# A change to a kernel

A Trainium2 kernel in raw Bass. Each change is traced through the code before it is run; then its result is given, and at the end why.

## The inputs

From the reference program:

~~~python
kernel_name = 'mk_xattn_ffn_d2_seqx_r4_fa2ed1'
~~~

The reference program's inputs, by name, type and shape:

~~~text
x: float32 [4, 1024, 256]
ctx_768: float32 [4, 77, 192]
mask_BxS2_bk0: bool [4, 77]
mask_BxS2_bf1: bool [4, 77]
L0_xattn_ln_x_g: float32 [192]
L0_xattn_ln_x_b: float32 [192]
L0_xattn_ln_l_g: float32 [256]
L0_xattn_ln_l_b: float32 [256]
L0_xattn_qn_g: float32 [64]
L0_xattn_kn_g: float32 [64]
L0_xattn_Wq: float32 [256, 256]
L0_xattn_Wkv: float32 [512, 192]
L0_xattn_Wlkv: float32 [512, 256]
L0_xattn_Wo: float32 [256, 256]
L0_xattn_bo: float32 [256]
L0_ffn_router_w: float32 [8, 256]
L0_ffn_w1: float32 [8, 1024, 256]
L0_ffn_b1: float32 [8, 1024]
L0_ffn_w2: float32 [8, 256, 1024]
L0_ffn_b2: float32 [8, 256]
L1_xattn_Wq: float32 [256, 256]
L1_xattn_Wk: float32 [192, 256]
L1_xattn_Wv: float32 [192, 256]
L1_xattn_Wo: float32 [256, 256]
L1_ffn_gate_w: float32 [256, 8]
L1_ffn_w1: float32 [8, 256, 512]
L1_ffn_w2: float32 [8, 256, 512]
L1_ffn_w3: float32 [8, 512, 256]
~~~

## The kernel

This version passes the check below. Parts that the changes do not touch are left out, as marked.

~~~python
from contextlib import ExitStack
import concourse.bass as bass
from concourse import mybir
F32 = mybir.dt.float32
F16 = mybir.dt.float16
I32 = mybir.dt.int32
U32 = mybir.dt.uint32
U8 = mybir.dt.uint8
ALU = mybir.AluOpType
ACT = mybir.ActivationFunctionType
AX = mybir.AxisListType
P = 128
B = 4
S = 1024
T = B * S // P
TB = S // P
D = 256
DC = 192
M = 77
MP = 80
# ... lines 21 to 23 left out
H0, HD0 = 4, 64
# ... lines 25 to 35 left out
    def sb(self, name, shape, dt=F32):
        return self.stack.enter_context(self.nc.sbuf_tensor(name, shape, dt))
    def ps(self, name, shape, dt=F32):
        return self.stack.enter_context(self.nc.psum_tensor(name, shape, dt))
    def sem(self, name):
        handle = self.nc.alloc_semaphore(name=name)
        self.own.append(handle)
        return handle
# ... lines 44 to 51 left out
    g.ident = mem.sb("ident", [P, P])
    g.ident16 = mem.sb("ident16", [P, P], F16)
    g.ones = mem.sb("ones", [P, P])
    g.neghalf = mem.sb("neghalf", [P, 64])
    g.stats = mem.sb("stats", [P, T, 6])
    g.mean = mem.sb("mean", [P, T])
    g.rstd = mem.sb("rstd", [P, T])
    g.gain = mem.sb("gain", [P, HD0])
    g.shift = mem.sb("shift", [P, B + 1])
# ... lines 61 to 71 left out
    g.x_home = mem.sem("x_home")
    g.w_home = [mem.sem(f"w_home{i}") for i in range(2)]
def attention0_inputs(nc, g, a):
    with ExitStack() as st:
# ... lines 76 to 78 left out
        stats = m.sb("stats_c", [M, B, 6])
        mv = m.sb("mv_c", [M, B, 2])
        ve = m.sb("ve_c", [M, B])
        rstd = m.sb("rstd_c", [M, B])
        lnT = m.sb("lnT_c", [P, 2, B, M])
# ... lines 84 to 86 left out
        sq = m.sb("sq_c", [M, B, D])
# ... lines 88 to 107 left out
        t_done, ev, kv_done, sq_done = m.sem("c_t_done"), m.sem("c_ev"), m.sem("c_kv"), m.sem("c_sq")
        x_step, ld_next = m.sem("c_x"), m.sem("ld_next")
        hi_done, kt_done, kt_ev = m.sem("c_hi"), m.sem("c_ktd"), m.sem("c_ktev")
# ... lines 111 to 130 left out
        def _(act):
# ... lines 132 to 150 left out
            act.activation(lnT[:, 0], tr[:, 2, 0:B * M].rearrange("p (b m) -> p b m", b=B), ACT.Identity,
                           bias=bx[:, 0:1], scale=gx[:, 0:1]).then_inc(ev, 1)
# ... lines 153 to 197 left out
        def _(dve):
# ... lines 199 to 219 left out
            dve.tensor_scalar(g.bias1[:], mask1[:], 1.0, -MASKED, ALU.subtract, ALU.mult).then_inc(k1_step, 1)
            for b in range(B - 1):
                token_rows(b)
            dve.wait_ge(sq_done, 1)
            dve.tensor_reduce(ss[:], sq[:].rearrange("p b (h d) -> p (b h) d", d=HD0), AX.X,
                              ALU.add).then_inc(v_step, 1)
            dve.wait_ge(v_step, 14)
            dve.tensor_scalar(ss[:], ss[:], 1.0 / HD0, RMS_EPS ** 2, ALU.mult, ALU.max).then_inc(v_step, 1)
# ... lines 228 to 231 left out
            dve.wait_ge(sq_done, 2)
# ... lines 233 to 241 left out
            dve.tensor_scalar(g.shift[:, B:B + 1], gabs[:], -float(HD0), None, ALU.mult).then_inc(v_step, 1)
            dve.tensor_scalar(g.shift[0:M, 0:B], mask[:], 1.0, -MASKED, ALU.subtract, ALU.mult).then_inc(v_step, 1)
            dve.wait_ge(v_step, 20)
            dve.tensor_scalar(g.shift[0:M, 0:B], g.shift[0:M, 0:B], g.shift[0:M, B:B + 1], None,
                              ALU.add).then_inc(v_step, 1)
            dve.wait_ge(hi_done, 1)
            dve.tensor_tensor(khl[:, 1], kn[:], khl[:, 0], ALU.subtract).then_inc(v_step, 1)
# ... lines 249 to 261 left out
        def _(pe):
            def keep_going(n):
                for _ in range(n):
                    pe.matmul(kv[:, 0, :], g.ident16[:, 0:M], g.blank[:].bitcast(F16).rearrange("p c d -> p (c d)")[:, 0:2 * D],
# ... lines 266 to 270 left out
            def turn(src, k0):
                for b in range(B):
                    pe.transpose(tr[:, k0, b * M:(b + 1) * M], src[:, b, 0:P], g.ident[0:M, 0:M])
                    last = pe.transpose(tr[0:DC - P, k0 + 1, b * M:(b + 1) * M], src[:, b, P:DC],
                                        g.ident[0:M, 0:M])
# ... lines 276 to 283 left out
            for b in range(B):
                pe.matmul(kv[:, b, :], lnT[:, 0, b, :], wkv[:, 0, :], start=True, stop=False)
                last = pe.matmul(kv[:, b, :], lnT[0:DC - P, 1, b, :], wkv[0:DC - P, 1, :], start=False, stop=True)
# ... lines 287 to 299 left out
            pe.wait_ge(hi_done, 1)
            pe.wait_ge(v_step, 22)
            t16 = tr[:].bitcast(F16)
            for n in range(2):
                for h in range(2 * B):
                    last = pe.transpose(t16[:, n, h * MP:h * MP + M],
                                        khl[:, n, 2 * h:2 * h + 2, :].rearrange("p o d -> p (o d)"), g.ident16[0:M, 0:M])
            last.then_inc(kt_done, 1)
def summarise(dve, g, run, t0, t1, twice):
    seen = 7 * (run - 1)
    tmp, ve = g.stat_tmp[:, :, t0:t1], g.stat_ve[:, t0:t1]
    stats, steps = g.stats[:, t0:t1, :], g.stat_steps
    dve.tensor_tensor(tmp[:, 0, :], stats[:, :, 1], stats[:, :, 4], ALU.add).then_inc(steps, 1)
    dve.tensor_tensor(tmp[:, 1, :], stats[:, :, 1], stats[:, :, 4], ALU.subtract).then_inc(steps, 1)
    dve.tensor_tensor(tmp[:, 2, :], stats[:, :, 2], stats[:, :, 5], ALU.add).then_inc(steps, 1)
    dve.wait_ge(steps, seen + 3)
    dve.tensor_scalar(g.mean[:, t0:t1], tmp[:, 0, :], 0.5, None, ALU.mult).then_inc(steps, 1)
    dve.tensor_tensor(tmp[:, 3, :], tmp[:, 1, :], tmp[:, 1, :], ALU.mult).then_inc(steps, 1)
    dve.wait_ge(steps, seen + 5)
    dve.scalar_tensor_tensor(tmp[:, 0, :], tmp[:, 3, :], D / 4, tmp[:, 2, :], ALU.mult, ALU.add).then_inc(steps, 1)
    dve.wait_ge(steps, seen + 6)
    grow, eps = (1.0 + LN_EPS, LN_EPS ** 2) if twice else (1.0, LN_EPS)
    dve.tensor_scalar(ve, tmp[:, 0, :], grow / D, eps, ALU.mult, ALU.add).then_inc(steps, 1)
def roots(pool, g, run, t0, t1):
    pool.wait_ge(g.stat_steps, 7 * run)
    pool.tensor_tensor(g.rstd[:, t0:t1], g.stat_ve[:, t0:t1], g.neghalf[:, t0:t1], ALU.pow).then_inc(g.stat_roots, 1)
def attention0(nc, g, a):
    HALF = S // 2
# ... lines 328 to 334 stand in the diff
        lnT = m.sb("lnT0", [P, 2, 2, P])
        w, gl, bl, bo, wo = g.wqkv, g.gl, g.bl, g.bo, g.wo
        sq = m.sb("sq0", [P, 2, 2 * D])
        ss = m.sb("ss0", [P, 2, 2 * H0])
# ... lines 339 to 379 stand in the diff
            for spare, done in zip(g.spare, w_kept):
                sp.dma_start(spare.rearrange("(c p) d -> p c d", p=P), g.blank[:]).then_inc(done, 16)
            sp.dma_start(g.zrows[B * S:B * S + SPARE, :].rearrange("(c p) d -> p c d", p=P), g.blank[:].bitcast(F16)
                         ).then_inc(g.cleared, 16)
            for home, made in zip(g.second, (g.k1, g.v1, g.bias1)):
                sp.dma_start(home, made[:]).then_inc(second_kept, 16)
            for i, gate in enumerate((a["routerT"], a["gate"])):
                sp.dma_start(g.gw[:, i], gate.rearrange("(k p) e -> p k e", p=P)).then_inc(g.cleared, 16)
            def fetch(j):
                src, first = g.pieces[0][j % EACH]
                fetched = src(j // EACH)
                sp.dma_start(raw[:, j % 2:j % 2 + 1, :].rearrange("p o (k n) -> p (o k) n", k=fetched.shape[1]), fetched
                             ).then_inc(w_ld[j % 2], 16)
            def keep(j):
                first = g.pieces[0][j % EACH][1]
                sp.wait_ge(w_lo, j + 1)
# ... lines 396 to 401 stand in the diff
            fetch(1)
            for j in range(TB * B):
# ... lines 404 to 641 stand in the diff
                pool.wait_ge(ss_done, 2 * t + 2)
                pool.tensor_tensor(rn[:, i, :], ss[:, i, :], g.neghalf[:, 0:2 * H0], ALU.pow).then_inc(rn_done, 1)
# ... lines 644 to 733 stand in the diff
    eng.wait_ge(g.consts, 4)
C = 2
BLOCKS = (2 * B * S + E * (P - 1)) // P
PAIRS = (2 * B * S // P - E) // C
NT = PAIRS + BLOCKS - C * PAIRS
PIECE = 1024
SPARE = C * P
# ... lines 741 to 743 left out
LAST = (B - 1) * TB
def bring_home(eng, g, layer, e):
    if e > 0:
        eng.wait_ge(g.w_home[layer], 32 * e)
    first = 0
    for home in g.homes:
        n = home.shape[3]
        eng.dma_start(home[:, :, e, :], g.parts[layer][:, :, e, first:first + n]).then_inc(g.w_home[layer], 16)
        first += n
def route(nc, g, layer):
    R = 4
# ... lines 755 to 757 left out
    with ExitStack() as st:
# ... lines 759 to 761 left out
        parts = g.x[:].bitcast(F16)
# ... lines 763 to 770 left out
        after, ecol, odd_col = m.sb(nm("after"), [P, NT, E]), m.sb(nm("ecol"), [P, NT]), m.sb(nm("odd_col"), [P, NT])
# ... lines 772 to 790 left out
        z_done, hi_done, lo_done = m.sem(nm("z_")), m.sem(nm("hi")), m.sem(nm("lo"))
# ... lines 792 to 796 left out
        apart_done, lane_act, lane_dve, same_done, block_done, inv_done = (
# ... lines 798 to 801 left out
        def _(sp):
# ... lines 803 to 812 left out
            sp.wait_ge(g.x_home, 16 * B * (layer + 1))
# ... lines 814 to 827 left out
        def _(pe):
            def turn(t):
                pe.wait_ge(z_done, t + 1)
# ... lines 831 to 863 left out
        def _(act):
# ... lines 865 to 873 left out
            def exponentials(b):
                ts = slice(b * TB, (b + 1) * TB)
                act.wait_ge(shifted, b + 1)
                act.activation(ex[:, ts, :], l2[:, ts, :], ACT.Exp).then_inc(ex_done, 1)
                act.activation(e1[:, ts], sm[:, ts], ACT.Exp).then_inc(ex_done, 1)
# ... lines 879 to 886 left out
            for n in range(0, SETS, 2):
                if n:
                    act.wait_ge(lane_act, n // 2)
                for w in range(WAYS):
                    c = n * WAYS + w
                    last = act.activation(apart[:, w, :], lanes[:], ACT.Abs,
                                          bias=lane[:].rearrange("p k t -> p (k t)")[:, c:c + 1])
# ... lines 894 to 903 left out
        def _(dve):
            def center(t):
                if t >= R:
                    dve.wait_ge(t_done, t - R + 1)
                dve.tensor_scalar(z[:, t % R, :], g.x[:, t, :], g.mean[:, t:t + 1], g.rstd[:, t:t + 1],
                                  ALU.subtract, ALU.mult).then_inc(z_done, 1)
# ... lines 910 to 1034 left out
def experts(nc, g, a, layer):
    F = F0 if layer == 0 else F1
    NF = F // P
# ... lines 1038 to 1055 left out
    def out_of(i, c):
        return 1 if single[i] else c
    def out_free(i, c):
        return next((blocks[j] + d + 1 for j in reversed(range(i)) for d in range(cols[j]) if out_of(j, d) == out_of(i, c)), 0)
    with ExitStack() as st:
# ... lines 1061 to 1067 left out
        hl = m.sb(nm("hl"), [P, 2, NF, C * P], F16)
# ... lines 1069 to 1074 left out
        py = [m.ps(nm(f"pyt{i}"), [P, 2, D]) for i in range(C)]
# ... lines 1076 to 1082 left out
        if layer == 0:
            raw = flat[:, 0:2 * PIECE].rearrange("p (s n) -> p s n", s=2)
            split = flat[:, 2 * PIECE:4 * PIECE].bitcast(F16).rearrange("p (s o n) -> p s o n", s=2, o=2)
            w_ld, w_kept = ([m.sem(f"x_{n}{i}") for i in range(2)] for n in ("w_ld", "w_kept"))
            w_hi, w_lo = m.sem("x_w_hi"), m.sem("x_w_lo")
        g_done = m.sem_if(layer == 1, nm("gd"))
        up_done, act_done = m.sem(nm("up")), m.sem(nm("act"))
        hi_done, lo_done, dn_done, yev = m.sem(nm("hid")), m.sem(nm("lod")), m.sem(nm("dn")), m.sem(nm("yev"))
# ... lines 1091 to 1143 left out
        def _(pool):
            def gather(i):
                if i >= 2:
                    pool.wait_ge(t_done, i - 1)
                for c in range(cols[i]):
                    at = bass.IndirectOffsetOnAxis(ap=g.slot_token[:, column[i] + c:column[i] + c + 1], axis=0)
                    pool.indirect_dma_start(zt[:, i % 2, c, :], None, g.zrows, at).then_inc(ld[i % 2], 16)
            def add_rows(i):
# ... lines 1152 to 1154 left out
                for c in range(cols[i]):
                    pool.wait_ge(yev, blocks[i] + c + 1)
                    at = bass.IndirectOffsetOnAxis(ap=g.slot_token[:, column[i] + c:column[i] + c + 1], axis=0)
# ... lines 1158 to 1238 left out
        def _(act):
            def weight_high(j):
                act.wait_ge(w_ld[j % 2], 16 * (j // 2 + 1))
                act.wait_ge(w_kept[j % 2], 16 * (j // 2 + 1))
                act.mul(split[:, j % 2, 0, :], raw[:, j % 2, :], WS).then_inc(w_hi, 1)
# ... lines 1244 to 1255 left out
            def high(i, q):
                n = len(units(i)) // cols[i] * blocks[i] + q
                act.wait_ge(g_done if layer else act_done, n + 1)
                if q == 0 and finished(i):
                    act.wait_ge(dn_done, finished(i))
                act.copy(hh[:, i % 2, per[i] * q:per[i] * q + per[i], 0:cols[i] * P],
                         parted(hidden(gt if layer else h32, n), i)).then_inc(hi_done, 1)
# ... lines 1263 to 1275 left out
            def weight_low(j):
                dve.wait_ge(w_hi, j + 1)
                dve.scalar_tensor_tensor(split[:, j % 2, 1, :], raw[:, j % 2, :], WS, split[:, j % 2, 0, :],
                                         ALU.mult, ALU.subtract).then_inc(w_lo, 1)
# ... lines 1280 to 1292 left out
            def low(i, q):
                n = len(units(i)) // cols[i] * blocks[i] + q
                if q == 0 and finished(i):
                    dve.wait_ge(dn_done, finished(i))
                dve.wait_ge(hi_done, n + 1)
                own = (slice(None), i % 2, slice(per[i] * q, per[i] * q + per[i]), slice(0, cols[i] * P))
                dve.tensor_tensor(hl[own], parted(hidden(gt if layer else h32, n), i), hh[own], ALU.subtract
                                  ).then_inc(lo_done, 1)
# ... lines 1301 to 1339 left out
def attention1(nc, g, a, at):
    R = 4
    LAG = 4
    SLOT = 4
    C = 4
# ... lines 1345 to 1348 left out
        zT = m.sb("zT1", [P, 2, P])
        qT = m.sb("qT1", [P, 2, P])
# ... lines 1351 to 1355 left out
        oT = m.sb("oT1", [P, 2, P])
        v = m.sb("vcur", [M, H1, 32])
        keys = m.sb("kcur", [P, 2, 2, M])
        stats = m.sb("stats1", [P, R, 6])
        mv = m.sb("mv1", [P, R, 2])
        ve = m.sb("ve1", [P, R])
        rstd = m.sb("rstd1", [P, R])
# ... lines 1363 to 1366 left out
        z_done, t_done, zT_ev, q_done, q_ev = (m.sem("b_" + n) for n in ("z", "t", "zTev", "q", "qev"))
        s_done, add_done, max_done, sub_done, e_done = (m.sem("b_" + n) for n in ("s", "add", "max", "sub", "e"))
        sum_done, r_done, n_done = (m.sem("b_" + n) for n in ("sum", "r", "n"))
        pt_done, pt_ev, v_done, o_done, o_ev, y_done, x_done, st_done = (
            m.sem("b_" + n) for n in ("pt", "ptev", "v", "o", "oev", "y", "x", "st"))
# ... lines 1372 to 1519 left out
            def body(base, b0, c, live):
                if c == SUMMARY:
                    roots(pool, g, 4, 0, LAST)
                if live(c + 1):
                    i = (c + 1) % R
                    pool.wait_ge(ve_done, base + c + 2)
                    pool.tensor_tensor(rstd[:, i:i + 1], ve[:, i:i + 1], g.neghalf[:, 0:1], ALU.pow).then_inc(root_done, 1)
                d = c - LAG
                if live(c - 3):
                    i = (c - 3) % SLOT
                    pool.wait_ge(r_done, base + c - 2)
                    pool.tensor_tensor(s[:, i], s[:, i], per_key(rs[:, i, :]), ALU.mult).then_inc(n_done, 1)
                if live(c - 1):
                    i = (c - 1) % SLOT
                    pool.wait_ge(max_done, base + c)
                    pool.tensor_tensor(s[:, i], s[:, i], per_key(mx[:, i, :]), ALU.subtract).then_inc(sub_done, 1)
# ... lines 1536 to 1538 left out
            def center(base, c):
                t = base + c
                if c > 1:
                    dve.wait_ge(t_done, t - 1)
                i = c % R
                dve.wait_ge(root_done, t + 1)
                dve.tensor_scalar(z[:, c % 2:c % 2 + 1, :], g.x[:, bass.ds(t, 1), :], mv[:, i, 0:1],
                                  rstd[:, i:i + 1], ALU.subtract, ALU.mult).then_inc(z_done, 1)
# ... lines 1547 to 1633 left out
    g.rows = [nc.dram_tensor("token_rows", [B * S + SPARE, D], F32, kind="Internal").ap(), out]
# ... lines 1635 to 1653 left out
            g.kctx = m.sb("kctx", [P, 2, 2 * B, MP], F16)
            g.vctx = m.sb("vctx", [M, B, D])
# ... lines 1656 to 1658 left out
            g.bl = m.sb("bl", [P, 2])
# ... lines 1660 to 1702 left out
~~~

## The check

Each version is built for the chip and then run in the instruction-level simulator with its race detector on. The run must end, and the outputs must be finite and agree with the reference within bounds. A version can fail by a data race, a semaphore race, a deadlock, NaN or inf, wrong values, a read of memory that it has not written, or a refusal by the build. The simulator fills memory that was never written with NaN and refuses most reads of bytes that still belong to an earlier tile.

## Change 1, to the kernel above

~~~diff
--- before.py
+++ after.py
@@ -328,7 +328,14 @@
     KT = TB + 1
     UNITS = 4
     STEPS = UNITS * KT
+    SLOTS = STEPS // 2
     EACH = TB * B // E
+    KEYS = S + MP
+    pieces_head = {3: 0, 6: 1}
+    BESIDE = (1, 2, 4, 7, 8, 11, 12, 14, 15)
+    pieces_at = {(b, j): 2 + len(BESIDE) * b + i for b in range(B - 1) for i, j in enumerate(BESIDE)}
+    pieces_at.update({(B - 1, j): TB * B - 3 + i for i, j in enumerate((5, 9, 13))})
+    ROWS_AFTER = 4
     with ExitStack() as st:
         m = Mem(nc, st)
         z = m.sb("z0", [P, 2, D])
@@ -339,41 +346,79 @@
         rn = m.sb("rn0", [P, 2, 2 * H0])
         qk = m.sb("qk0", [P, 2, 2 * H0, HD0])
         hl = m.sb("hl0", [P, 2, 2, 2 * H0, HD0], F16)
-        qT = m.sb("qT", [P, 2, 2, S], F16)
-        kT = m.sb("kT", [P, 2, 2, S + MP], F16)
-        v = m.sb("v0", [P, KT, D])
+        turned = m.sb("turned", [P, 2, 2, 2, 2, KEYS], F16)
+        v = m.sb("v0", [P, 2, KT, D])
         pr = m.sb("probs", [P, 4, 2, HALF])
         acc = m.sb("acc", [P, 2, 2, HALF])
+        raw_o = m.sb("raw_o", [P, 2, HALF])
         oT = m.sb("oT0", [P, 2, HALF])
         rden = m.sb("rden", [P, 2, HALF])
-        cshift = m.sb("cshift", [M, 1])
+        cshift = m.sb("cshift", [M, B])
         raw = m.sb("w_raw0", [P, 2, PIECE])
         split = m.sb("w_split0", [P, 2, 2, PIECE], F16)
         lo = m.ps("lower_banks", [P, 4, 512])
         mid = m.ps("middle_banks", [P, 2, 512])
         hi = m.ps("upper_banks", [P, 2, 512])
-        zT = lo[:, 0, 0:2 * P].rearrange("p (k t) -> p k t", k=2)
-        pqk = [lo[:, 1 + i, :] for i in range(3)]
-        pv = [mid[:, i, 0:D] for i in range(2)]
-        t3 = hi[:].bitcast(F16).rearrange("p a (h t) -> p a h t", t=P)[:, :, 0:4, :].rearrange("p a (f n) t -> p a f n t", f=2)
         sc = lo[:].rearrange("p (s j) q -> p s j q", s=2)
-        po = [mid[:, i, :] for i in range(2)]
-        pden = hi[:, 0, :]
+        po = mid[:, 0, :]
+        t3 = [hi[:].bitcast(F16)[:, i, :].rearrange("p (h t) -> p h t", t=P) for i in range(2)]
+        zT_turn = hi[:, 0, 0:2 * P].rearrange("p (k t) -> p k t", k=2)
+        pden = hi[:, 1, :]
         py = hi[:, 1, :].rearrange("p (c d) -> p c d", c=2)
-        def y_bank(i):
-            return py if i < 3 else pden.rearrange("p (c d) -> p c d", c=2)
+        spare_py = hi[:, 0, :].rearrange("p (c d) -> p c d", c=2)
+        def zT_of(t):
+            return lo[:, 0, 0:2 * P].rearrange("p (k t) -> p k t", k=2) if t < TB else zT_turn
+        def qk_bank(t):
+            return lo[:, 1 + t % 3, :] if t < TB else mid[:, 1, :]
+        def v_bank(t):
+            return mid[:, t % 2, 0:D] if t < TB else hi[:, 1, 0:D]
+        def parts_bank(t):
+            return t3[t % 2] if t < TB else t3[0]
+        def y_bank(x):
+            return spare_py if x == UNITS * B - 1 else py
+        def queries(b, part, pair):
+            return turned[:, b % 2, 0, part, pair, :]
+        def keys(b, part, pair):
+            return turned[:, b % 2, 1, part, pair, :]
         z_done, t1_done, e1_done, mm_done = m.sem("l_z"), m.sem("l_t1"), m.sem("l_e1"), m.sem("l_mm")
         sq_done, v_ev, ss_done, rn_done, qk_done = m.sem("l_sq"), m.sem("l_v"), m.sem("l_ss"), m.sem("l_rn"), m.sem("l_qk")
         hi_done, lo_done, t3_done, e3_done = m.sem("l_hi"), m.sem("l_lo"), m.sem("l_t3"), m.sem("l_e3")
         n_done, bo_done, vc_done = m.sem("l_n"), m.sem("l_bo"), m.sem("l_vc")
         s_done, e_done, pv_done = m.sem("a_s"), m.sem("a_e"), m.sem("a_pv")
         acc_done, den_done, r_done, inv_done = m.sem("a_acc"), m.sem("a_den"), m.sem("a_r"), m.sem("a_inv")
+        ou_done = m.sem("a_ou")
         o_done, y_done, x_done, st_done = m.sem("a_o"), m.sem("a_y"), m.sem("a_x"), m.sem("a_st")
         w_ld, w_kept = ([m.sem(f"a_{n}{i}") for i in range(2)] for n in ("w_ld", "w_kept"))
         w_hi, w_lo = m.sem("a_w_hi"), m.sem("a_w_lo")
         second_kept = m.sem("a_second")
         recycle(nc, g, m)
         block = st.enter_context(nc.Block())
+        def rows(k):
+            return P if k < TB else M
+        LAG = 4
+        def pipeline(stages):
+            for s in range(-1, TB + LAG):
+                for stage, lag, start in stages:
+                    if start <= s - lag < TB:
+                        stage(s - lag)
+        def turned_at(b, j):
+            return b < B - 1 and j % 2 == 0 and j // 2 < TB
+        def projected_at(b, j):
+            return b < B - 1 and j % 2 == 1 and 0 < j < 2 * TB
+        def parted_at(b, j):
+            return b < B - 1 and j % 2 == 1 and 0 <= (j - 3) // 2 < TB
+        DEN_AT = {0: -1, 6: 0, 10: 1, 16: 2}
+        OUT_AT = {2: -2, 4: -1, 12: 0, 14: 1}
+        def den_of(b, j):
+            u = UNITS * b + DEN_AT[j] if j in DEN_AT else -1
+            return u if u >= 0 else None
+        def out_of(b, j):
+            x = UNITS * b + OUT_AT[j] if j in OUT_AT else -1
+            return x if x >= 0 else None
+        def units_before(b, j):
+            return UNITS * b - 1 + sum(at < j for at in DEN_AT)
+        def outputs_before(b, j):
+            return UNITS * b - 2 + sum(at < j for at in OUT_AT)
         @block.sync
         def _(sp):
             sp.wait_ge(g.marked, 1)
@@ -396,6 +441,8 @@
                 sp.dma_start(g.parts[0][:, :, j // EACH, first:first + PIECE], split[:, j % 2]).then_inc(w_kept[j % 2], 16)
             def x_rows(b):
                 sp.wait_ge(x_done, UNITS * (b + 1))
+                if b > 0:
+                    sp.wait_ge(g.x_home, 16 * b)
                 sp.dma_start(g.rows[0][b * S:(b + 1) * S, :].rearrange("(t p) d -> p t d", p=P),
                              g.x[:, b * TB:(b + 1) * TB, :]).then_inc(g.x_home, 16)
             fetch(0)
@@ -404,238 +451,237 @@
                 keep(j)
                 if j + 2 < TB * B:
                     fetch(j + 2)
-                if j >= TB and j % TB == 1:
-                    x_rows(j // TB - 1)
+                b, at = divmod(j - 2, len(BESIDE))
+                if 1 <= b < B - 1 and at == ROWS_AFTER:
+                    x_rows(b - 1)
+                if j == TB * B - 2:
+                    x_rows(B - 2)
             x_rows(B - 1)
             sp.wait_ge(g.cleared, 48)
             sp.wait_ge(second_kept, 48)
             for i in range(2):
                 sp.wait_ge(w_kept[i], 16 * (TB * B // 2 + 1))
-        def rows(k):
-            return P if k < TB else M
-        LAG = 4
-        def pipeline(stages):
-            for s in range(-1, TB + LAG):
-                for stage, lag, start in stages:
-                    if start <= s - lag < TB:
-                        stage(s - lag)
-        def batches(eng, body):
-            with eng.Fori(0, B - 1) as b:
-                body(b, True)
-            body(B - 1, False)
         @block.tensor
         def _(pe):
-            def turn_z(first, l):
-                t, i = first + l, l % 2
+            def turn_z(t):
                 pe.wait_ge(z_done, t + 1)
-                if l >= 1:
+                if 1 <= t < TB:
                     pe.wait_ge(e1_done, t)
+                if t >= TB:
+                    pe.wait_ge(e3_done, t if t % TB == 0 else t - 1)
                 for k in range(2):
-                    last = pe.transpose(zT[:, k, :], z[:, i, k * P:(k + 1) * P], g.ident[:])
+                    last = pe.transpose(zT_of(t)[:, k, :], z[:, t % 2, k * P:(k + 1) * P], g.ident[:])
                 last.then_inc(t1_done, 1)
-            def project(first, l):
-                t, i = first + l, l % 2
-                if l >= 3:
+            def project(t):
+                pe.wait_ge(e1_done, t + 1)
+                if 3 <= t < TB:
                     pe.wait_ge(qk_done, t - 2)
                     pe.wait_ge(sq_done, t - 2)
-                if l >= 2:
+                if 2 <= t < TB:
                     pe.wait_ge(v_ev, t - 1)
-                pe.wait_ge(e1_done, t + 1)
+                if t >= TB:
+                    pe.wait_ge(qk_done, t)
+                    pe.wait_ge(sq_done, t)
+                    pe.wait_ge(v_ev, t)
                 for k in range(2):
-                    pe.matmul(pqk[l % 3], lnT[:, i, k, :], w[:, k, 0:2 * D], start=(k == 0), stop=(k == 1))
+                    pe.matmul(qk_bank(t), lnT[:, t % 2, k, :], w[:, k, 0:2 * D], start=(k == 0), stop=(k == 1))
                 for k in range(2):
-                    last = pe.matmul(pv[i], lnT[:, i, k, :], w[:, k, 2 * D:], start=(k == 0), stop=(k == 1))
+                    last = pe.matmul(v_bank(t), lnT[:, t % 2, k, :], w[:, k, 2 * D:], start=(k == 0), stop=(k == 1))
                 last.then_inc(mm_done, 1)
-            def turn_parts(first, l):
-                t, i = first + l, l % 2
+            def turn_parts(t):
                 pe.wait_ge(hi_done, t + 1)
                 pe.wait_ge(lo_done, t + 1)
-                if l >= 1:
-                    pe.wait_ge(e3_done, 2 * t)
+                if 2 <= t < TB:
+                    pe.wait_ge(e3_done, t - 1)
+                if t >= TB:
+                    pe.wait_ge(e1_done, t + 1 if t % TB == TB - 1 else t + 2)
                 for what in range(2):
                     for part in range(2):
                         for pair in range(2):
                             h = what * H0 + 2 * pair
-                            last = pe.transpose(t3[:, what, part, pair, :],
-                                                hl[:, i, part, h:h + 2, :].rearrange("p o d -> p (o d)"), g.ident16[:])
+                            last = pe.transpose(parts_bank(t)[:, 4 * what + 2 * part + pair, :],
+                                                hl[:, t % 2, part, h:h + 2, :].rearrange("p o d -> p (o d)"), g.ident16[:])
                 last.then_inc(t3_done, 1)
-            def scores(b, n):
-                u, k = divmod(n, KT)
+            def scores(n):
+                b, s = divmod(n, STEPS)
+                u, k = divmod(s, KT)
                 half, pair = divmod(u, 2)
                 if n >= 2:
-                    pe.wait_ge(e_done, STEPS * b + n - 1)
+                    pe.wait_ge(e_done, n - 1)
                 else:
-                    pe.wait_ge(e1_done, TB * b + TB)
-                    pe.wait_ge(qk_done, TB * b + TB - 1 + n)
-                if n < TB:
-                    pe.wait_ge(e3_done, 2 * TB * b + 2 * max(n + 1, TB // 2))
-                if n == TB:
+                    pe.wait_ge(e1_done, TB)
+                    pe.wait_ge(qk_done, TB - 1 + n)
+                if s < TB:
+                    pe.wait_ge(e3_done, TB * b + max(s + 1, TB // 2))
+                if s == TB:
                     pe.wait_ge(vc_done, 3 * b + 3)
                 for product, (kp, qp) in enumerate(((0, 0), (0, 1), (1, 0))):
                     for j in range(2):
                         dims = slice(j * HD0, (j + 1) * HD0)
-                        last = pe.matmul(sc[0:rows(k), n % 2, j, :], kT[dims, kp, pair, k * P:k * P + rows(k)],
-                                         qT[dims, qp, pair, half * HALF:(half + 1) * HALF],
+                        last = pe.matmul(sc[0:rows(k), n % 2, j, :], keys(b, kp, pair)[dims, k * P:k * P + rows(k)],
+                                         queries(b, qp, pair)[dims, half * HALF:(half + 1) * HALF],
                                          start=(product == 0), stop=(product == 2))
                 last.then_inc(s_done, 1)
-            def values(b, n):
-                u, k = divmod(n, KT)
+            def values(n):
+                b, s = divmod(n, STEPS)
+                u, k = divmod(s, KT)
                 pair = u % 2
-                pe.wait_ge(e_done, STEPS * b + n + 1)
-                if k == 0 and u >= 2:
-                    pe.wait_ge(o_done, UNITS * b + u - 1)
+                pe.wait_ge(e_done, n + 1)
+                if n == 0:
+                    pe.wait_ge(v_ev, TB)
+                if k == 0 and n > 0:
+                    pe.wait_ge(ou_done, UNITS * b + u)
                 for j in range(2):
                     h = 2 * pair + j
-                    last = pe.matmul(po[u % 2][j * HD0:(j + 1) * HD0, :], v[0:rows(k), k, h * HD0:(h + 1) * HD0],
+                    last = pe.matmul(po[j * HD0:(j + 1) * HD0, :], v[0:rows(k), b % 2, k, h * HD0:(h + 1) * HD0],
                                      pr[0:rows(k), n % 4, j, :], start=(k == 0), stop=(k == KT - 1))
                 last.then_inc(pv_done, 1)
-            def denominators(b, u):
-                pe.wait_ge(acc_done, TB * (UNITS * b + u + 1))
+            def denominators(u, tile, added):
+                pe.wait_ge(acc_done, TB * (u + 1))
+                pe.wait_ge(v_ev, tile)
                 if u > 0:
-                    pe.wait_ge(r_done, UNITS * b + u)
+                    pe.wait_ge(r_done, u)
+                if added > 0:
+                    pe.wait_ge(x_done, added)
                 for j in range(2):
                     last = pe.matmul(pden[j * HD0:(j + 1) * HD0, :], g.ones[:, 0:HD0], acc[:, u % 2, j, :],
                                      start=True, stop=True)
                 last.then_inc(den_done, 1)
-            def output(b, half):
-                pe.wait_ge(o_done, UNITS * b + 2 * half + 2)
-                for r in range(2):
-                    i = 2 * half + r
-                    if 0 < i < 3:
-                        pe.wait_ge(x_done, UNITS * b + i)
-                    for c in range(2):
-                        tok = (2 * r + c) * P
-                        for pair in range(2):
-                            last = pe.matmul(y_bank(i)[:, c, :], oT[:, pair, tok:tok + P], wo[:, pair, :],
-                                             start=(pair == 0), stop=(pair == 1))
-                    last.then_inc(y_done, 1)
-            def body(b, more):
-                first = b * TB
-                pipeline([(lambda l: turn_z(first, l), 0, 2), (lambda l: project(first, l), 1, 2),
-                          (lambda l: turn_parts(first, l), 4, 0), (lambda l: l >= TB - 2 and scores(b, l - TB + 2), 3, 0)])
-                for n in range(STEPS):
-                    if n % 2 == 0:
-                        if n:
-                            scores(b, n + 1)
-                        if n + 2 < STEPS:
-                            scores(b, n + 2)
-                    values(b, n)
-                    u, k = divmod(n, KT)
-                    if u > 0 and k == 1:
-                        denominators(b, u - 1)
-                    if u == 2 and k == 6:
-                        output(b, 0)
-                if more:
-                    turn_z(first + TB, 0)
-                denominators(b, UNITS - 1)
-                if more:
-                    turn_z(first + TB, 1)
-                    pe.wait_ge(o_done, UNITS * b + UNITS - 1)
-                    project(first + TB, 0)
-                output(b, 1)
-                if more:
-                    project(first + TB, 1)
-                pe.wait_ge(x_done, UNITS * b + UNITS)
-            turn_z(0, 0)
-            turn_z(0, 1)
-            project(0, 0)
-            project(0, 1)
-            batches(pe, body)
+            def output(x, tile, inverted):
+                pe.wait_ge(o_done, 2 * (x // 2) + 2)
+                pe.wait_ge(v_ev, tile)
+                pe.wait_ge(r_done, inverted)
+                if 0 < x < UNITS * B - 1:
+                    pe.wait_ge(x_done, x)
+                for c in range(2):
+                    tok = (2 * (x % 2) + c) * P
+                    for pair in range(2):
+                        last = pe.matmul(y_bank(x)[:, c, :], oT[:, pair, tok:tok + P], wo[:, pair, :],
+                                         start=(pair == 0), stop=(pair == 1))
+                last.then_inc(y_done, 1)
+            def between(b, j):
+                tile = min(TB * (b + 1) + j // 2, TB * B)
+                if turned_at(b, j):
+                    turn_z(tile)
+                if den_of(b, j) is not None:
+                    denominators(den_of(b, j), tile, outputs_before(b, j))
+                if out_of(b, j) is not None:
+                    output(out_of(b, j), tile, units_before(b, j))
+                if projected_at(b, j):
+                    if units_before(b, j) > 0:
+                        pe.wait_ge(r_done, units_before(b, j))
+                    if outputs_before(b, j) > 0:
+                        pe.wait_ge(x_done, outputs_before(b, j))
+                    project(tile)
+                if parted_at(b, j):
+                    turn_parts(TB * (b + 1) + (j - 3) // 2)
+            turn_z(0)
+            turn_z(1)
+            project(0)
+            project(1)
+            pipeline([(turn_z, 0, 2), (project, 1, 2), (turn_parts, 4, 0),
+                      (lambda l: l >= TB - 2 and scores(l - TB + 2), 3, 0)])
+            for b in range(B):
+                for j in range(SLOTS):
+                    n = STEPS * b + 2 * j
+                    if n:
+                        scores(n + 1)
+                    if n + 2 < STEPS * B:
+                        scores(n + 2)
+                    values(n)
+                    between(b, j)
+                    values(n + 1)
+            denominators(UNITS * B - 1, TB * B, UNITS * B - 2)
+            output(UNITS * B - 2, TB * B, UNITS * B)
+            output(UNITS * B - 1, TB * B, UNITS * B)
+            pe.wait_ge(x_done, UNITS * B)
         @block.scalar
         def _(act):
-            def gain_and_shift(first, l):
-                t, i = first + l, l % 2
+            def gain_and_shift(t):
                 act.wait_ge(t1_done, t + 1)
-                if l >= 2:
+                if t >= 2:
                     act.wait_ge(mm_done, t - 1)
                 for k in range(2):
-                    last = act.activation(lnT[:, i, k, :], zT[:, k, :], ACT.Identity, bias=bl[:, k:k + 1],
+                    last = act.activation(lnT[:, t % 2, k, :], zT_of(t)[:, k, :], ACT.Identity, bias=bl[:, k:k + 1],
                                           scale=gl[:, k:k + 1])
                 last.then_inc(e1_done, 1)
-            def squares(first, l):
-                t, i = first + l, l % 2
+            def squares(t):
                 act.wait_ge(mm_done, t + 1)
-                if l >= 2:
+                if t >= 2:
                     act.wait_ge(ss_done, 2 * t - 2)
-                act.activation(sq[:, i, :], pqk[l % 3], ACT.Square).then_inc(sq_done, 1)
-                act.copy(v[:, l, :], pv[i]).then_inc(v_ev, 1)
-            def high(first, l):
-                t, i = first + l, l % 2
+                act.activation(sq[:, t % 2, :], qk_bank(t), ACT.Square).then_inc(sq_done, 1)
+                act.copy(v[:, t // TB % 2, t % TB, :], v_bank(t)).then_inc(v_ev, 1)
+            def high(t):
                 act.wait_ge(n_done, t + 1)
-                if l >= 2:
+                if t >= 2:
                     act.wait_ge(t3_done, t - 1)
-                act.copy(hl[:, i, 0], qk[:, i]).then_inc(hi_done, 1)
-            def parts_out(first, l):
-                act.wait_ge(t3_done, first + l + 1)
-                act.copy(qT[:, :, :, l * P:(l + 1) * P], t3[:, 0]).then_inc(e3_done, 1)
-                act.copy(kT[:, :, :, l * P:(l + 1) * P], t3[:, 1]).then_inc(e3_done, 1)
-            def weight_high(b, q):
-                act.wait_ge(w_ld[q % 2], 16 * (TB // 2) * b + 16 * (q // 2) + 16)
-                act.wait_ge(w_kept[q % 2], 16 * (TB // 2) * b + 16 * (q // 2) + 16)
+                act.copy(hl[:, t % 2, 0], qk[:, t % 2]).then_inc(hi_done, 1)
+            def parts_out(t):
+                act.wait_ge(t3_done, t + 1)
+                at = t % TB * P
+                act.copy(turned[:, t // TB % 2, :, :, :, at:at + P].rearrange("p w f n t -> p (w f n) t"), parts_bank(t)
+                         ).then_inc(e3_done, 1)
+            def weight_high(q):
+                act.wait_ge(w_ld[q % 2], 16 * (q // 2) + 16)
+                act.wait_ge(w_kept[q % 2], 16 * (q // 2) + 16)
                 act.mul(split[:, q % 2, 0, :], raw[:, q % 2, :], WS).then_inc(w_hi, 1)
-            def exponentials(b, n):
-                u, k = divmod(n, KT)
-                if k == 5:
-                    weight_high(b, 4 + u)
-                act.wait_ge(s_done, STEPS * b + n + 1)
+            def exponentials(n):
+                b, s = divmod(n, STEPS)
+                u, k = divmod(s, KT)
+                act.wait_ge(s_done, n + 1)
                 if n >= 4:
                     u4, k4 = divmod(n - 4, KT)
-                    act.wait_ge(pv_done, STEPS * b + n - 3)
-                    act.wait_ge(acc_done, TB * (UNITS * b + u4) + max(k4, 1))
+                    act.wait_ge(pv_done, n - 3)
+                    act.wait_ge(acc_done, TB * u4 + max(k4, 1))
                 r = rows(k)
-                if n == TB:
+                if s == TB:
                     act.wait_ge(vc_done, 3 * b + 3)
-                bias = g.shift[:, B:B + 1] if k < TB else cshift[:]
+                bias = g.shift[:, B:B + 1] if k < TB else cshift[:, b:b + 1]
                 act.activation(pr[0:r, n % 4], sc[0:r, n % 2], ACT.Exp, bias=bias).then_inc(e_done, 1)
-            def inverse(b, u):
-                act.wait_ge(den_done, UNITS * b + u + 1)
+            def product_out(u):
+                act.wait_ge(pv_done, KT * (u + 1))
                 if u >= 2:
-                    act.wait_ge(o_done, UNITS * b + u - 1)
+                    act.wait_ge(o_done, u - 1)
+                act.copy(raw_o[:, u % 2, :], po).then_inc(ou_done, 1)
+            def inverse(u):
+                act.wait_ge(den_done, u + 1)
+                if u >= 2:
+                    act.wait_ge(o_done, u - 1)
                 act.activation(rden[:, u % 2, :], pden, ACT.Ln).then_inc(r_done, 1)
-                act.wait_ge(r_done, UNITS * b + u + 1)
+                act.wait_ge(r_done, u + 1)
                 act.activation(rden[:, u % 2, :], rden[:, u % 2, :], ACT.Exp, scale=-1.0).then_inc(inv_done, 1)
-            def head(first):
-                gain_and_shift(first, 0)
-                gain_and_shift(first, 1)
-                squares(first, 0)
-                squares(first, 1)
-            def head_beside_tail(b):
-                first = b * TB + TB
-                gain_and_shift(first, 0)
-                inverse(b, UNITS - 1)
-                gain_and_shift(first, 1)
-                squares(first, 0)
-                squares(first, 1)
-            def body(b, more):
-                first = b * TB
-                pipeline([(lambda l: high(first, l), 3, 0), (lambda l: gain_and_shift(first, l), 0, 2),
-                          (lambda l: squares(first, l), 1, 2), (lambda l: parts_out(first, l), 4, 0),
-                          (lambda l: l % 2 and weight_high(b, l // 2), 1, 0),
-                          (lambda l: l >= TB - 2 and exponentials(b, l - TB + 2), 4, 0)])
-                for n in range(2, STEPS):
-                    u, k = divmod(n, KT)
-                    if u > 0 and k == 4:
-                        inverse(b, u - 1)
-                    exponentials(b, n)
-                if more:
-                    head_beside_tail(b)
-                else:
-                    inverse(b, UNITS - 1)
-            head(0)
-            batches(act, body)
-        def sum_up(dve, b, n):
-            u, k = divmod(n, KT)
-            if k == 0:
-                return
-            dve.wait_ge(e_done, STEPS * b + n + 1)
-            if k == 1:
-                if u >= 2:
-                    dve.wait_ge(den_done, UNITS * b + u - 1)
-                dve.tensor_tensor(acc[:, u % 2], pr[:, (n - 1) % 4], pr[:, n % 4], ALU.add).then_inc(acc_done, 1)
-            else:
-                dve.wait_ge(acc_done, TB * (UNITS * b + u) + k - 1)
-                r = rows(k)
-                dve.tensor_tensor(acc[0:r, u % 2], acc[0:r, u % 2], pr[0:r, n % 4], ALU.add).then_inc(acc_done, 1)
+            gain_and_shift(0)
+            gain_and_shift(1)
+            squares(0)
+            squares(1)
+            pipeline([(high, 3, 0), (gain_and_shift, 0, 2), (squares, 1, 2), (parts_out, 4, 0),
+                      (lambda l: l in pieces_head and weight_high(pieces_head[l]), 1, 0),
+                      (lambda l: l >= TB - 2 and exponentials(l - TB + 2), 4, 0)])
+            for b in range(B):
+                for j in range(SLOTS):
+                    n = STEPS * b + 2 * j
+                    tile = TB * (b + 1) + j // 2
+                    if n:
+                        exponentials(n + 1)
+                    if parted_at(b, j):
+                        high(TB * (b + 1) + (j - 3) // 2)
+                    if n + 2 < STEPS * B:
+                        exponentials(n + 2)
+                    if (2 * j + 1) % KT == 0:
+                        product_out(UNITS * b + (2 * j + 1) // KT - 1)
+                    if turned_at(b, j):
+                        gain_and_shift(tile)
+                    if den_of(b, j) is not None:
+                        inverse(den_of(b, j))
+                    if projected_at(b, j):
+                        squares(tile)
+                    if (b, j) in pieces_at:
+                        weight_high(pieces_at[b, j])
+                    if parted_at(b, j):
+                        parts_out(TB * (b + 1) + (j - 3) // 2)
+                    if (2 * j + 2) % KT == 0:
+                        product_out(UNITS * b + (2 * j + 2) // KT - 1)
+            inverse(UNITS * B - 1)
         @block.gpsimd
         def _(pool):
             def root(t, i):
@@ -644,90 +690,114 @@
                 pool.wait_ge(z_done, t + 1)
                 xt = g.x[:, bass.ds(t, 1), :].rearrange("p o d -> p (o d)")
                 pool.tensor_tensor(xt, xt, bo[:], ALU.add).then_inc(bo_done, 1)
-            with pool.Fori(0, B) as b:
+            for b in range(B):
                 pool.wait_ge(mm_done, b * TB + 1)
-                pool.tensor_copy(cshift[:], g.shift[0:M, bass.ds(b, 1)]).then_inc(vc_done, 1)
-                pool.tensor_copy(kT[:, :, :, S:S + M], g.kctx[:, :, bass.ds(2 * b, 2), 0:M]).then_inc(vc_done, 1)
-                pool.tensor_copy(v[0:M, TB, :], g.vctx[:, bass.ds(b, 1), :].rearrange("p o d -> p (o d)")).then_inc(vc_done, 1)
+                pool.tensor_copy(cshift[:, b:b + 1], g.shift[0:M, b:b + 1]).then_inc(vc_done, 1)
+                pool.tensor_copy(turned[:, b % 2, 1, :, :, S:S + M], g.kctx[:, :, 2 * b:2 * b + 2, 0:M]).then_inc(vc_done, 1)
+                pool.tensor_copy(v[0:M, b % 2, TB, :], g.vctx[:, b, :]).then_inc(vc_done, 1)
                 with pool.Fori(0, TB // 2) as n:
                     for i in range(2):
                         root(b * TB + 2 * n + i, i)
             roots(pool, g, 2, 0, LAST)
         @block.vector
         def _(dve):
-            def center(first, l):
-                t, i = first + l, l % 2
-                if l >= 2:
+            def center(t):
+                if t >= 2:
                     dve.wait_ge(t1_done, t - 1)
-                dve.tensor_scalar(z[:, i:i + 1, :], g.x[:, bass.ds(t, 1), :], g.mean[:, bass.ds(t, 1)],
-                                  g.rstd[:, bass.ds(t, 1)], ALU.subtract, ALU.mult).then_inc(z_done, 1)
-            def sums(first, l):
-                t, i = first + l, l % 2
+                dve.tensor_scalar(z[:, t % 2, :], g.x[:, t, :], g.mean[:, t:t + 1], g.rstd[:, t:t + 1],
+                                  ALU.subtract, ALU.mult).then_inc(z_done, 1)
+            def sums(t):
+                i = t % 2
                 dve.wait_ge(sq_done, t + 1)
                 dve.tensor_reduce(ss[:, i, :], sq[:, i, :].rearrange("p (h d) -> p h d", d=HD0), AX.X,
                                   ALU.add).then_inc(ss_done, 1)
                 dve.wait_ge(ss_done, 2 * t + 1)
                 dve.tensor_scalar(ss[:, i, :], ss[:, i, :], 1.0 / HD0, RMS_EPS ** 2, ALU.mult, ALU.max).then_inc(ss_done, 1)
-            def norm(first, l):
-                t, i = first + l, l % 2
+            def norm(t):
+                i = t % 2
                 dve.wait_ge(rn_done, t + 1)
-                if l >= 2:
+                if t >= 2:
                     dve.wait_ge(hi_done, t - 1)
-                dve.tensor_tensor(qk[:, i], pqk[l % 3].rearrange("p (h d) -> p h d", d=HD0),
+                dve.tensor_tensor(qk[:, i], qk_bank(t).rearrange("p (h d) -> p h d", d=HD0),
                                   rn[:, i, :].rearrange("p (h o) -> p h o", o=1).to_broadcast([P, 2 * H0, HD0]),
                                   ALU.mult).then_inc(qk_done, 1)
                 dve.wait_ge(qk_done, t + 1)
                 dve.tensor_tensor(qk[:, i, 0:H0, :], qk[:, i, 0:H0, :],
                                   g.gain[:].rearrange("p (o d) -> p o d", o=1).to_broadcast([P, H0, HD0]),
                                   ALU.mult).then_inc(n_done, 1)
-            def low(first, l):
-                t, i = first + l, l % 2
+            def low(t):
+                i = t % 2
                 dve.wait_ge(hi_done, t + 1)
                 dve.tensor_tensor(hl[:, i, 1], qk[:, i], hl[:, i, 0], ALU.subtract).then_inc(lo_done, 1)
-            def normalise(b, u):
-                half, pair = divmod(u, 2)
-                dve.wait_ge(inv_done, UNITS * b + u + 1)
-                dve.wait_ge(pv_done, STEPS * b + KT * (u + 1))
-                dve.tensor_tensor(oT[:, pair, :], po[u % 2], rden[:, u % 2, :], ALU.mult).then_inc(o_done, 1)
-            def residual(b, half):
+            def sum_up(n):
+                U, k = divmod(n, KT)
+                if k == 0:
+                    return
+                dve.wait_ge(e_done, n + 1)
+                if k == 1:
+                    if U >= 2:
+                        dve.wait_ge(den_done, U - 1)
+                    dve.tensor_tensor(acc[:, U % 2], pr[:, (n - 1) % 4], pr[:, n % 4], ALU.add).then_inc(acc_done, 1)
+                else:
+                    dve.wait_ge(acc_done, TB * U + k - 1)
+                    r = rows(k)
+                    dve.tensor_tensor(acc[0:r, U % 2], acc[0:r, U % 2], pr[0:r, n % 4], ALU.add).then_inc(acc_done, 1)
+            def normalise(u):
+                dve.wait_ge(inv_done, u + 1)
+                dve.wait_ge(ou_done, u + 1)
+                if u % 2 == 0 and u > 0:
+                    dve.wait_ge(y_done, u)
+                dve.tensor_tensor(oT[:, u % 2, :], raw_o[:, u % 2, :], rden[:, u % 2, :], ALU.mult).then_inc(o_done, 1)
+            def residual(x):
+                b, i = divmod(x, UNITS)
                 dve.wait_ge(bo_done, TB * b + TB)
-                for r in range(2):
-                    i = 2 * half + r
-                    dve.wait_ge(y_done, UNITS * b + i + 1)
-                    xt = g.x[:, bass.ds(b * TB + 2 * i, 2), :]
-                    dve.tensor_tensor(xt, xt, y_bank(i), ALU.add).then_inc(x_done, 1)
-                    dve.wait_ge(x_done, UNITS * b + i + 1)
-                    for c in range(2):
-                        t = bass.ds(b * TB + 2 * i + c, 1)
-                        dve.bn_stats(g.stats[:, t, :], g.x[:, t, :]).then_inc(st_done, 1)
-            def weight_low(b, q):
-                dve.wait_ge(w_hi, TB * b + q + 1)
+                dve.wait_ge(y_done, x + 1)
+                t = b * TB + 2 * i
+                xt = g.x[:, t:t + 2, :]
+                dve.tensor_tensor(xt, xt, y_bank(x), ALU.add).then_inc(x_done, 1)
+                dve.wait_ge(x_done, x + 1)
+                for c in range(2):
+                    dve.bn_stats(g.stats[:, t + c, :], g.x[:, t + c, :]).then_inc(st_done, 1)
+            def weight_low(q):
+                dve.wait_ge(w_hi, q + 1)
                 dve.scalar_tensor_tensor(split[:, q % 2, 1, :], raw[:, q % 2, :], WS, split[:, q % 2, 0, :],
                                          ALU.mult, ALU.subtract).then_inc(w_lo, 1)
-            def body(b, more):
-                first = b * TB
-                pipeline([(lambda l: center(first, l), -1, 2), (lambda l: low(first, l), 3, 0),
-                          (lambda l: norm(first, l), 2, 0), (lambda l: sums(first, l), 1, 0), (lambda l: l % 2 and weight_low(b, l // 2), 1, 0)])
-                if not more:
-                    dve.wait_ge(st_done, LAST)
-                    summarise(dve, g, 2, 0, LAST, False)
-                for n in range(STEPS):
-                    u, k = divmod(n, KT)
-                    sum_up(dve, b, n)
-                    if u > 0 and k == 5:
-                        normalise(b, u - 1)
-                    if k == 6:
-                        weight_low(b, 4 + u)
-                    if u == 2 and k == 7:
-                        residual(b, 0)
-                if more:
-                    center(first + TB, 0)
-                    center(first + TB, 1)
-                normalise(b, UNITS - 1)
-                residual(b, 1)
-            center(0, 0)
-            center(0, 1)
-            batches(dve, body)
+            center(0)
+            center(1)
+            pipeline([(center, -1, 2), (low, 3, 0), (norm, 2, 0), (sums, 1, 0),
+                      (lambda l: l in pieces_head and weight_low(pieces_head[l]), 1, 0)])
+            center(TB)
+            sum_up(1)
+            for b in range(B):
+                for j in range(SLOTS):
+                    n = STEPS * b + 2 * j
+                    tile = TB * (b + 1) + j // 2
+                    if n:
+                        sum_up(n + 1)
+                    if projected_at(b, j) and tile + 1 < TB * (b + 2):
+                        center(tile + 1)
+                    if parted_at(b, j):
+                        low(TB * (b + 1) + (j - 3) // 2)
+                    if projected_at(b, j - 1):
+                        norm(tile - 1)
+                    if n + 2 < STEPS * B:
+                        sum_up(n + 2)
+                    if den_of(b, j - 1) is not None:
+                        normalise(den_of(b, j - 1))
+                    if out_of(b, j) is not None:
+                        residual(out_of(b, j))
+                    if projected_at(b, j):
+                        sums(tile)
+                    if (b, j) in pieces_at:
+                        weight_low(pieces_at[b, j])
+                    if (b, j) == (B - 1, 6):
+                        dve.wait_ge(st_done, LAST)
+                        summarise(dve, g, 2, 0, LAST, False)
+                if b < B - 2:
+                    center(TB * (b + 2))
+            normalise(UNITS * B - 1)
+            residual(UNITS * B - 2)
+            residual(UNITS * B - 1)
             dve.wait_ge(st_done, T)
 def hold(eng, g, sem, value):
     eng.wait_ge(sem, value)
~~~

### Trace

1. The diff in order.
   - Constants: SLOTS, KEYS, piece tables, ROWS_AFTER.
   - SBUF: `qT`/`kT` become `turned`, doubled by batch parity; `v` is doubled; `raw_o` is new; `cshift` gets B columns.
   - PSUM: for tiles of 8 and up, zT and parts use hi0, qk uses mid1, v uses hi1; `po` is mid0; `pden` and `py` share hi1.
   - `ou_done` is new; `e3_done` now counts one per tile.
   - sync: new places for `x_rows`, with an `x_home` wait.
   - PE, ACT and DVE: loops unrolled, projection of batch b+1 interleaved with attention of b.
   - gpsimd: the batch loop is a Python loop with parity indices.

2. Constants. KT=9, STEPS=36, SLOTS=18, 16 units. Pieces 0 and 1 are in the head, 2..28 beside batches 0..2, and 29, 30, 31 at (3,5), (3,9), (3,13). That makes 32, matching `range(TB * B)`. Weight q waits for `w_kept` 16(q//2)+16, which is the spare store plus all earlier keeps of that parity; piece q-2 always lies in an earlier slot.

3. Head banks. zT is lo0, qk lo1..3, v mid0/1, parts hi0/hi1. `turn_parts(t)` waits `e3_done` ≥ t-1, so the tile two back is out. `scores(0)` takes lo0 and lo1: `e1_done` 8 frees lo0 and `qk_done` 7 frees tile 6's lo1. `scores(1)` takes lo2 and lo3 with `qk_done` 8. `values(0)` into mid0 waits `v_ev` 8.

4. hi0 after the head. Slot (0,0): `turn_z(8)` waits `e3_done` 8. Slot 2: `turn_z(9)` follows `project(8)`, which waited `e1_done` 9. Slot 3: `turn_parts(8)` waits `e1_done` 10. Slot 4: `turn_z(10)` waits `e3_done` 9. Slot 15: `turn_parts(14)` waits `e1_done` 16. Is tile 14 out before `turn_parts(15)` at slot 17? No turn_z stands at slot 16 and no direct `e3_done` 15 wait appears. `hi_done` 16 is waited, though, and `high(15)` stands in ACT slot 17 behind `parts_out(14)` of slot 15. The Trainium skill's PSUM page calls the ScalarE queue strict FIFO. In addition, `values(34)` waits on an exponential behind that copy. The order follows from ACT's queue.

5. hi1, shared by v, pden and py. `project(8)` overwrites tile 7's parts, after `turn_z(8)` saw `e3_done` 8. At (0,6), `denominators(0, 11, 0)` waits `v_ev` 11, so tile 10, projected at slot 5, is out. At (0,7), project waits `r_done` = -1+2 = 1. At (0,12), `output(0)` waits `v_ev` 14, `r_done` 2 and `o_done` 2. Slot 13 project waits `x_done` 1. At (0,16), den(2) waits `x_done` -2+4 = 2. At (1,0), den(3) waits `x_done` 2 and `v_ev` 16; (1,2) waits `r_done` 4; (1,3) waits `x_done` 3. In the tail, den(15) waits `x_done` 14, `output(14)` waits `r_done` 16, and `output(15)` uses hi0, free since tile 31. Every change of user has its wait.

6. mid banks. `product_out(0)` stands in ACT slot 4 and waits `pv_done` 9; `values(9)` waits `ou_done` 1. `product_out(1)` ends slot 8 after `values(17)`; `values(18)` waits 2. Slots 13 and 17 give units 2 and 3. On mid1, project waits `qk_done` t and `sq_done` t, covering both readers; norm follows squares through ss and rn, so ACT and DVE do not read it together. No other matmul writes mid0 while its group is open.

7. Doubled buffers. `parts_out(16)` writes parity 0 at (1,3), behind PE's last batch 0 scores at (0,17). The pool copy for b=2 waits `mm_done` 17, raised at (1,1) behind `scores(35)` and `values(35)`. Values of batch 1 need tile 15's v: `v_ev` 16 was waited at (0,16). `scores(36)` at (0,17) waits `e3_done` 12 for query tiles 8..11; s=7 waits 16. Context keys at s=8 wait `vc_done` 3b+3.

8. Small rings. `raw_o` and `rden` wait `o_done` u-1. `oT`: `normalise(2)` waits `y_done` 2 at DVE slot 17, after outputs at 12 and 14; `normalise(4)` waits 4. `acc`: n=19 waits `den_done` 1 from slot 6, n=28 waits 2 from slot 10, n=37 waits 3 from slot 16, n=46 waits 4 from (1,0). Probability slots keep the `pv_done` and `acc_done` waits. sq, rn, qk and hl keep two-deep waits; norm(tile-1) on even slots precedes the next sums, so rn is read before the pool rewrites it.

9. Can the engines block each other? Slot 3: ACT `high(8)` needs norm(8) of DVE slot 2, which needs the pool root after sums(8) of slot 1. PE `project(9)` needs `qk_done` 9, also slot 2. PE `turn_parts(8)` needs high and low of slot 3, neither behind `values(7)`. Slot 12: the output needs normalise(1) of DVE slot 11, and DVE reaches residual(0) only after `sum_up(26)`, whose scores precede the output on PE. Slot 17: low(15) comes after `sum_up(35)`; of PE's work in slot 17, `exponentials(36)` needs only the scores issued at the slot's start. Centers: 8 before the loop, tile+1 at odd slots 1..13, 16 and 24 after batches 0 and 1; none is missing or doubled. No cycle forms.

10. sync. x_rows(0) follows keep(15) and waits `x_done` 4, reached at (1,4), while piece 15 is at (1,8). x_rows(1) follows keep(24), with `x_done` 8 at (2,4). x_rows(2) follows keep(30), with `x_done` 12 at (3,4). None withholds a fetch. The summary at (3,6) waits `st_done` 24, which residual(11) at (3,4) completes.

11. Operands. A parts bank is 8·128·2 = 2048 bytes, one bank. `(w f n)` merges with strides 4, 2 and 1 times KEYS, matching index 4·what+2·part+pair. The pool copy is [P,2,2,77] on both sides. Normalise reads two SBUF inputs from partition 0.

12. Space. `turned` is 35328 bytes against 17024; v grows 9216, raw_o is 4096 and cshift grows 12: 31628 more. The local SBUF tiles come to about 123 KB. The persistent tiles known here, led by x at 32 KB, suggest room, but several are left out, so the total cannot be formed.

13. Forecast: the waits follow each bank's change of user and the schedule drains. The riskiest new access is `turn_parts(15)` rewriting hi0, closed by `pe.wait_ge(hi_done, t + 1)` behind ACT's queue order. The remaining doubt is the unseen part of the SBUF total, or an overlooked order. A pass is expected.

Verdict before the run: it passes the check (chance of passing: 85 in 100).

### Result

The version passed the check.

## Why change 1 passed

A near version failed with a semaphore race:

~~~text
SemaphoreRace: Activation (I-5808) waits for semaphore $109 x_home >= 48, which can be met by SP (I-461) (incremented it to 48) and also by SP (I-463) (incremented it to 64): on hardware the wait may pass after either.
~~~

From that version to this one:

~~~diff
--- before.py
+++ after.py
@@ -442,4 +442,6 @@
             def x_rows(b):
                 sp.wait_ge(x_done, UNITS * (b + 1))
+                if b > 0:
+                    sp.wait_ge(g.x_home, 16 * b)
                 sp.dma_start(g.rows[0][b * S:(b + 1) * S, :].rearrange("(t p) d -> p t d", p=P),
                              g.x[:, b * TB:(b + 1) * TB, :]).then_inc(g.x_home, 16)
@@ -453,5 +455,6 @@
                 if 1 <= b < B - 1 and at == ROWS_AFTER:
                     x_rows(b - 1)
-            x_rows(B - 2)
+                if j == TB * B - 2:
+                    x_rows(B - 2)
             x_rows(B - 1)
             sp.wait_ge(g.cleared, 48)
~~~

The near version broke at the shared semaphore `g.x_home`. `x_rows` issues four stores, each ending in `.then_inc(g.x_home, 16)`, and a reader counts them.

In the near version, `x_rows(B - 2)` stood directly before `x_rows(B - 1)`, with only `x_done` waits. `x_done` says the residual rows are ready; it says nothing of the previous store having landed. The third and fourth stores could both be in flight, so Activation's wait for 48 could be met by I-461 (to 48) or I-463 (to 64). The Activation wait is in left-out lines. I-461 and I-463 are likely the last two row stores.

This version adds `sp.wait_ge(g.x_home, 16 * b)` for `b > 0`. The fourth store is issued only after `x_home` reaches 48, the third after 32 and the second after 16, so only one increment can carry the count to each threshold. The move of `x_rows(B - 2)` to `j == TB * B - 2` puts `keep(31)` between the last two stores. It does not itself wait on `x_home`. No run separates the two edits.

The rule is in the message, and the DMA page gives the chip's side: two DMAs in flight on one semaphore can fill the count before the earlier has fully landed.

The trace in hindsight. The forecast was right. Steps 3 to 9 carried it: the recounted bank handovers and slot orders agree with the code, for example `e3_done` 8 before `turn_z(8)` and `r_done` 1 at (0,7). Step 10 is incomplete: it checks `x_rows` only for `x_done` and for blocked fetches and never tests the `x_home` wait that step 1 lists, so the risk shown by the near run was not closed. The result settles the SBUF total that step 12 could not form, and for the simulator the hi0 reuse by `turn_parts(15)` that step 13 called riskiest. Step 12 rested partly on left-out lines.

To carry over. When DMA stores that share one counting semaphore are moved closer together, check for each count that is waited for that every store it does not count is ordered after the stores it counts have raised the semaphore, or after the wait itself, since a wait on the producer's semaphore, like `x_done` here, need not order the stores' increments.
